# One-hot table lookups extended to ten (stage, group) pairs, with a smaller product ring, a new batch and transpose schedule, and paced gathers

A Trainium2 kernel in raw Bass, reviewed for correctness before it was run.

## The reference

~~~python
import numpy as np
import jax
import jax.numpy as jnp
def _softmax(x, axis=-1):
    return jax.nn.softmax(x, axis=axis)
def _gelu(x):
    return jax.nn.gelu(x, approximate=True)
def _silu(x):
    return jax.nn.silu(x)
def _sigmoid(x):
    return jax.nn.sigmoid(x)
def _layernorm(x, axis=-1, eps=1e-05):
    m = jnp.mean(x, axis=axis, keepdims=True)
    v = jnp.var(x, axis=axis, keepdims=True)
    return (x - m) / jnp.sqrt(v + eps)
def _scatter_add(tgt, idx, src, axis=0):
    return tgt.at[idx].add(src)
def _segment_sum(src, seg, n):
    return jax.ops.segment_sum(src, seg, n)
kernel_name = 'mk_dlrm_tower_d1_rec_r8_ffe6a9'
def setup_inputs(seed: int=0):
    np.random.seed(seed)
    _w = jnp.asarray
    def _rec_inputs():
        import jax
        import jax.numpy as jnp
        _tk = jax.random.key(seed)
        dense_ctx = jax.random.normal(jax.random.fold_in(_tk, 190), (1024, 16), jnp.float32)
        ids = jnp.stack([jax.random.randint(jax.random.fold_in(_tk, 200 + f), (1024,), 0, v, jnp.int32) for f, v in enumerate([1250, 1250, 1000, 125000, 12500, 12500, 1250, 125000, 125000, 1000, 1000, 12500, 12500, 12500, 1000, 1000, 1000, 1000, 1250, 1000, 1000, 1250, 1250, 1000, 1000, 12500, 12500, 1000, 1250, 12500, 1000, 1250])], axis=1)
        tbl_0 = 0.05 * jax.random.normal(jax.random.fold_in(_tk, 500 + 0), (1250, 64), jnp.float32)
        tbl_1 = 0.05 * jax.random.normal(jax.random.fold_in(_tk, 500 + 1), (1250, 64), jnp.float32)
        tbl_2 = 0.05 * jax.random.normal(jax.random.fold_in(_tk, 500 + 2), (1000, 64), jnp.float32)
        tbl_3 = 0.05 * jax.random.normal(jax.random.fold_in(_tk, 500 + 3), (125000, 64), jnp.float32)
        tbl_4 = 0.05 * jax.random.normal(jax.random.fold_in(_tk, 500 + 4), (12500, 64), jnp.float32)
        tbl_5 = 0.05 * jax.random.normal(jax.random.fold_in(_tk, 500 + 5), (12500, 64), jnp.float32)
        tbl_6 = 0.05 * jax.random.normal(jax.random.fold_in(_tk, 500 + 6), (1250, 64), jnp.float32)
        tbl_7 = 0.05 * jax.random.normal(jax.random.fold_in(_tk, 500 + 7), (125000, 64), jnp.float32)
        tbl_8 = 0.05 * jax.random.normal(jax.random.fold_in(_tk, 500 + 8), (125000, 64), jnp.float32)
        tbl_9 = 0.05 * jax.random.normal(jax.random.fold_in(_tk, 500 + 9), (1000, 64), jnp.float32)
        tbl_10 = 0.05 * jax.random.normal(jax.random.fold_in(_tk, 500 + 10), (1000, 64), jnp.float32)
        tbl_11 = 0.05 * jax.random.normal(jax.random.fold_in(_tk, 500 + 11), (12500, 64), jnp.float32)
        tbl_12 = 0.05 * jax.random.normal(jax.random.fold_in(_tk, 500 + 12), (12500, 64), jnp.float32)
        tbl_13 = 0.05 * jax.random.normal(jax.random.fold_in(_tk, 500 + 13), (12500, 64), jnp.float32)
        tbl_14 = 0.05 * jax.random.normal(jax.random.fold_in(_tk, 500 + 14), (1000, 64), jnp.float32)
        tbl_15 = 0.05 * jax.random.normal(jax.random.fold_in(_tk, 500 + 15), (1000, 64), jnp.float32)
        tbl_16 = 0.05 * jax.random.normal(jax.random.fold_in(_tk, 500 + 16), (1000, 64), jnp.float32)
        tbl_17 = 0.05 * jax.random.normal(jax.random.fold_in(_tk, 500 + 17), (1000, 64), jnp.float32)
        tbl_18 = 0.05 * jax.random.normal(jax.random.fold_in(_tk, 500 + 18), (1250, 64), jnp.float32)
        tbl_19 = 0.05 * jax.random.normal(jax.random.fold_in(_tk, 500 + 19), (1000, 64), jnp.float32)
        tbl_20 = 0.05 * jax.random.normal(jax.random.fold_in(_tk, 500 + 20), (1000, 64), jnp.float32)
        tbl_21 = 0.05 * jax.random.normal(jax.random.fold_in(_tk, 500 + 21), (1250, 64), jnp.float32)
        tbl_22 = 0.05 * jax.random.normal(jax.random.fold_in(_tk, 500 + 22), (1250, 64), jnp.float32)
        tbl_23 = 0.05 * jax.random.normal(jax.random.fold_in(_tk, 500 + 23), (1000, 64), jnp.float32)
        tbl_24 = 0.05 * jax.random.normal(jax.random.fold_in(_tk, 500 + 24), (1000, 64), jnp.float32)
        tbl_25 = 0.05 * jax.random.normal(jax.random.fold_in(_tk, 500 + 25), (12500, 64), jnp.float32)
        tbl_26 = 0.05 * jax.random.normal(jax.random.fold_in(_tk, 500 + 26), (12500, 64), jnp.float32)
        tbl_27 = 0.05 * jax.random.normal(jax.random.fold_in(_tk, 500 + 27), (1000, 64), jnp.float32)
        tbl_28 = 0.05 * jax.random.normal(jax.random.fold_in(_tk, 500 + 28), (1250, 64), jnp.float32)
        tbl_29 = 0.05 * jax.random.normal(jax.random.fold_in(_tk, 500 + 29), (12500, 64), jnp.float32)
        tbl_30 = 0.05 * jax.random.normal(jax.random.fold_in(_tk, 500 + 30), (1000, 64), jnp.float32)
        tbl_31 = 0.05 * jax.random.normal(jax.random.fold_in(_tk, 500 + 31), (1250, 64), jnp.float32)
        _rk = jax.random.fold_in(_tk, 7)
        W_top1 = 0.0441942 * jax.random.normal(jax.random.fold_in(_tk, 801), (512, 512), jnp.float32)
        W_top2 = 0.0441942 * jax.random.normal(jax.random.fold_in(_tk, 802), (512, 256), jnp.float32)
        W_top3 = 0.0625 * jax.random.normal(jax.random.fold_in(_tk, 803), (256, 1), jnp.float32)
        b_top1 = jnp.zeros((512,), jnp.float32)
        b_top2 = jnp.zeros((256,), jnp.float32)
        return (dense_ctx, ids, tbl_0, tbl_1, tbl_2, tbl_3, tbl_4, tbl_5, tbl_6, tbl_7, tbl_8, tbl_9, tbl_10, tbl_11, tbl_12, tbl_13, tbl_14, tbl_15, tbl_16, tbl_17, tbl_18, tbl_19, tbl_20, tbl_21, tbl_22, tbl_23, tbl_24, tbl_25, tbl_26, tbl_27, tbl_28, tbl_29, tbl_30, tbl_31, W_top1, b_top1, W_top2, b_top2, W_top3)
    dense_ctx, ids, tbl_0, tbl_1, tbl_2, tbl_3, tbl_4, tbl_5, tbl_6, tbl_7, tbl_8, tbl_9, tbl_10, tbl_11, tbl_12, tbl_13, tbl_14, tbl_15, tbl_16, tbl_17, tbl_18, tbl_19, tbl_20, tbl_21, tbl_22, tbl_23, tbl_24, tbl_25, tbl_26, tbl_27, tbl_28, tbl_29, tbl_30, tbl_31, W_top1, b_top1, W_top2, b_top2, W_top3 = _rec_inputs()
    def _L0_rec_setup():
        import jax, jax.numpy as jnp
        import numpy as np
        BATCH = 256
        NUM_FIELDS = 32
        EMBED = 64
        NPAIRS = NUM_FIELDS * (NUM_FIELDS - 1) // 2
        ROW, COL = np.triu_indices(NUM_FIELDS, k=1)
        ROW = jnp.asarray(ROW)
        COL = jnp.asarray(COL)
        key = jax.random.key(seed)
        k1, k2 = jax.random.split(key)
        emb_inputs = jax.random.normal(k1, (BATCH, NUM_FIELDS, EMBED), dtype=jnp.float32)
        fan_in = NPAIRS * EMBED
        fan_out = EMBED * EMBED
        std = float(np.sqrt(2.0 / (fan_in + fan_out)))
        kernel = jax.random.normal(k2, (EMBED, NPAIRS, EMBED), dtype=jnp.float32) * std
        return {'emb_inputs': emb_inputs, 'kernel': kernel}
    _L0_rec_all = _L0_rec_setup()
    _L0_rec_in = {k: v for k, v in _L0_rec_all.items() if k in ('kernel',)}
    del _L0_rec_all
    return {'dense_ctx': dense_ctx, 'ids': ids, 'tbl_0': tbl_0, 'tbl_1': tbl_1, 'tbl_2': tbl_2, 'tbl_3': tbl_3, 'tbl_4': tbl_4, 'tbl_5': tbl_5, 'tbl_6': tbl_6, 'tbl_7': tbl_7, 'tbl_8': tbl_8, 'tbl_9': tbl_9, 'tbl_10': tbl_10, 'tbl_11': tbl_11, 'tbl_12': tbl_12, 'tbl_13': tbl_13, 'tbl_14': tbl_14, 'tbl_15': tbl_15, 'tbl_16': tbl_16, 'tbl_17': tbl_17, 'tbl_18': tbl_18, 'tbl_19': tbl_19, 'tbl_20': tbl_20, 'tbl_21': tbl_21, 'tbl_22': tbl_22, 'tbl_23': tbl_23, 'tbl_24': tbl_24, 'tbl_25': tbl_25, 'tbl_26': tbl_26, 'tbl_27': tbl_27, 'tbl_28': tbl_28, 'tbl_29': tbl_29, 'tbl_30': tbl_30, 'tbl_31': tbl_31, 'W_top1': W_top1, 'b_top1': b_top1, 'W_top2': W_top2, 'b_top2': b_top2, 'W_top3': W_top3, 'L0_rec_kernel': _L0_rec_in['kernel']}
def reference(dense_ctx, ids, tbl_0, tbl_1, tbl_2, tbl_3, tbl_4, tbl_5, tbl_6, tbl_7, tbl_8, tbl_9, tbl_10, tbl_11, tbl_12, tbl_13, tbl_14, tbl_15, tbl_16, tbl_17, tbl_18, tbl_19, tbl_20, tbl_21, tbl_22, tbl_23, tbl_24, tbl_25, tbl_26, tbl_27, tbl_28, tbl_29, tbl_30, tbl_31, W_top1, b_top1, W_top2, b_top2, W_top3, L0_rec_kernel):
    import jax
    import jax.numpy as jnp
    def _L0_rec_ref(emb_inputs, kernel):
        import jax, jax.numpy as jnp
        import numpy as np
        BATCH = 256
        NUM_FIELDS = 32
        EMBED = 64
        NPAIRS = NUM_FIELDS * (NUM_FIELDS - 1) // 2
        ROW, COL = np.triu_indices(NUM_FIELDS, k=1)
        ROW = jnp.asarray(ROW)
        COL = jnp.asarray(COL)
        p = emb_inputs[:, ROW]
        q = emb_inputs[:, COL]
        kp = jnp.einsum('bpj,ipj->bpi', p, kernel)
        outputs = jnp.sum(kp * q, axis=-1)
        return outputs[:, None, :]
    e = jnp.stack([tbl_0[ids[:, 0]], tbl_1[ids[:, 1]], tbl_2[ids[:, 2]], tbl_3[ids[:, 3]], tbl_4[ids[:, 4]], tbl_5[ids[:, 5]], tbl_6[ids[:, 6]], tbl_7[ids[:, 7]], tbl_8[ids[:, 8]], tbl_9[ids[:, 9]], tbl_10[ids[:, 10]], tbl_11[ids[:, 11]], tbl_12[ids[:, 12]], tbl_13[ids[:, 13]], tbl_14[ids[:, 14]], tbl_15[ids[:, 15]], tbl_16[ids[:, 16]], tbl_17[ids[:, 17]], tbl_18[ids[:, 18]], tbl_19[ids[:, 19]], tbl_20[ids[:, 20]], tbl_21[ids[:, 21]], tbl_22[ids[:, 22]], tbl_23[ids[:, 23]], tbl_24[ids[:, 24]], tbl_25[ids[:, 25]], tbl_26[ids[:, 26]], tbl_27[ids[:, 27]], tbl_28[ids[:, 28]], tbl_29[ids[:, 29]], tbl_30[ids[:, 30]], tbl_31[ids[:, 31]]], axis=1)
    z = _L0_rec_ref(e, L0_rec_kernel)
    z = z.reshape(z.shape[0], -1)
    h = jnp.concatenate([z, dense_ctx], axis=1)
    h = jnp.maximum(h @ W_top1 + b_top1, 0.0)
    h = jnp.maximum(h @ W_top2 + b_top2, 0.0)
    y = h @ W_top3
    return y
_drawn_inputs = setup_inputs
def setup_inputs(seed=0):
    import zlib
    import numpy as np
    out = dict(_drawn_inputs(seed))
    spreads = {'b_top1': (0.0, 0.1), 'b_top2': (0.0, 0.1)}
    factors = {'tbl_0': 8.0,
     'tbl_1': 8.0,
     'tbl_2': 8.0,
     'tbl_3': 8.0,
     'tbl_4': 8.0,
     'tbl_5': 8.0,
     'tbl_6': 8.0,
     'tbl_7': 8.0,
     'tbl_8': 8.0,
     'tbl_9': 8.0,
     'tbl_10': 8.0,
     'tbl_11': 8.0,
     'tbl_12': 8.0,
     'tbl_13': 8.0,
     'tbl_14': 8.0,
     'tbl_15': 8.0,
     'tbl_16': 8.0,
     'tbl_17': 8.0,
     'tbl_18': 8.0,
     'tbl_19': 8.0,
     'tbl_20': 8.0,
     'tbl_21': 8.0,
     'tbl_22': 8.0,
     'tbl_23': 8.0,
     'tbl_24': 8.0,
     'tbl_25': 8.0,
     'tbl_26': 8.0,
     'tbl_27': 8.0,
     'tbl_28': 8.0,
     'tbl_29': 8.0,
     'tbl_30': 8.0,
     'tbl_31': 8.0,
     'L0_rec_kernel': 8.0}
    for name, (base, spread) in spreads.items():
        noise = np.random.default_rng([zlib.crc32(name.encode()), seed]).standard_normal(out[name].shape)
        drawn = base * np.exp(spread * noise) if base else spread * noise
        out[name] = jnp.asarray(drawn.astype(out[name].dtype))
    for name, factor in factors.items():
        out[name] = (out[name] * factor).astype(out[name].dtype)
    return out
~~~

## The kernel before

This version passed the check below.

~~~python
import numpy as np
import concourse.bass as bass
import concourse.mybir as mybir
F32 = mybir.dt.float32
I32 = mybir.dt.int32
ALU = mybir.AluOpType
ACT = mybir.ActivationFunctionType
BATCH, FIELDS, EMBED, DENSE = 1024, 32, 64, 16
HID1, HID2 = 512, 256
P = 128
HALVES = 2
ROWS = BATCH // HALVES
BLOCKS = BATCH // P
GROUPS = FIELDS // 2
FOURS = FIELDS // 4
TILES = FIELDS * (FIELDS - 1) // 4
SLOTS = TILES // 2
FC = (2 * TILES + DENSE) // P
CHUNK_TILES = P // 2
N1, N2 = HID1 // P, HID2 // P
K_LOAD = 8
K_AHEAD = 3
KP_RING = 3
PROD_RING = 12
LAG = 4
RAW_RING = 4
WIDTH = 256
STAGES = (1, 1, 1, 1)
LAST = len(STAGES) - 1
STAGES_PER_HALF = ROWS // WIDTH
BATCH_UNITS = (5, 6, 5)
MIX0_ODD, GROUP_AT, MIX0_EVEN, MIX1_AT, MIX1_RING = 0, 1, 2 * GROUPS + 1, 2 * GROUPS + 2, 4
PLACES = MIX1_AT + MIX1_RING
def mixed_fields(m, i):
    if m % 2 == 0:
        return (4 * m, 4 * m + 3) if i == 0 else (4 * m + 1, 4 * m + 3)
    return (4 * m + 2, 4 * m + 1) if i == 0 else (4 * m + 2, 4 * m)
def slot_order():
    order = []
    for k in range(2, GROUPS):
        for a in range(2 * (k // 2)):
            order.append(((2 * a, (k, None)), (2 * a + 1, (k, None))))
        if k >= 5 and (k % 4 == 1 or k == GROUPS - 1):
            m = 2 * ((k - 5) // 4) if k < GROUPS - 1 else FOURS - 2
            order.append(((4 * m, (2 * m + 1, None)), (4 * m + 1, (0, m))))
            order.append(((4 * m + 4, (0, m + 1)), (4 * m + 5, (2 * m + 3, None))))
            if m % 4 == 2:
                order.append(((4 * m - 6, (1, m - 2)), (4 * m - 1, (1, m - 1))))
                order.append(((4 * m + 2, (1, m)), (4 * m + 7, (1, m + 1))))
    return order
SLOT = slot_order()
assert len(SLOT) == SLOTS
assert all(a[0] % 2 == 0 and b[0] % 2 == 1 for a, b in SLOT)
def partners(tile):
    factor, m = tile[1]
    return (2 * factor, 2 * factor + 1) if m is None else mixed_fields(m, factor)
TILE = [tile for slot in SLOT for tile in slot]
assert len({frozenset((tile[0], f)) for tile in TILE for f in partners(tile)}) == 2 * TILES
def group_place(st, k):
    return GROUP_AT + GROUPS * (st % 2) + k
def mixed_place(i, m):
    if i == 0:
        return MIX0_ODD if m % 2 else MIX0_EVEN
    return MIX1_AT + m % MIX1_RING
def factor_place(st, tile):
    factor, m = tile[1]
    return group_place(st, factor) if m is None else mixed_place(factor, m)
def groups_of(tile):
    owner, (factor, m) = tile
    return [owner // 2, factor] if m is None else [owner // 2, 2 * m, 2 * m + 1]
LOOKUP = (0, 2, 4)
SMALL, SMALL_C = 1000, 8
HOT_UNITS = 2 * SMALL_C * WIDTH // (2 * ROWS)
DENSE_AT = 24
UNIT_SLOTS = ROWS // WIDTH
UNIT = [(st, s) for st in range(len(STAGES)) for s in range(0, SLOTS, UNIT_SLOTS)]
UNITS = len(UNIT)
CHUNK_UNITS = CHUNK_TILES // (2 * UNIT_SLOTS)
def unit_slots(u):
    return range(UNIT[u][1], UNIT[u][1] + UNIT_SLOTS)
def unit_at(st, s):
    return (st * SLOTS + s) // UNIT_SLOTS
def batches():
    out = []
    for st in range(len(STAGES)):
        for c in range(0, SLOTS // UNIT_SLOTS, CHUNK_UNITS):
            first, end = c, min(c + CHUNK_UNITS, SLOTS // UNIT_SLOTS)
            for n in BATCH_UNITS:
                out.append((st, unit_at(st, 0) + first, min(n, end - first)))
                first += out[-1][2]
            assert first == end
    return out
BATCHES = batches()
BATCH_OF = [b for b, (st, u, n) in enumerate(BATCHES) for i in range(n)]
def batch_tiles(b):
    st, first, n = BATCHES[b]
    return [(2 * s + q, u, i, q) for u in range(first, first + n) for i, s in enumerate(unit_slots(u))
            for q in range(2)]
def summed_behind(b):
    st, first, n = BATCHES[b + 1]
    return first + min(LAG, n) - 1
def chunk_end(st, c):
    t = min((c + 1) * CHUNK_TILES, TILES) - 1
    return BATCH_OF[unit_at(st, t // 2)]
def mix_unit(st, m):
    k = min(2 * m + 2, GROUPS - 1)
    return unit_at(st, next(s for s in range(SLOTS) if SLOT[s][0][1] == (k, None))) + 2
def mixed_free(st, m):
    places = [mixed_place(i, m) for i in range(2)]
    before = [u for u in range(mix_unit(st, m)) for s in unit_slots(u) for tile in SLOT[s]
              if tile[1][1] is not None and mixed_place(*tile[1]) in places]
    return max(before) + 1 if before else 0
def gather_order():
    gathers, events = [], []
    for st, n in enumerate(STAGES):
        for k in range(0, GROUPS, n):
            first = len(gathers)
            if st or k not in LOOKUP:
                gathers += [(g, st) for g in range(k, k + n)]
            events.append((st, k, n, range(first, len(gathers))))
    return gathers, events
GATHER, EVENT = gather_order()
EVENT_OF = [e for e, (st, k, n, raws) in enumerate(EVENT) for r in raws]
def lookup_of(e):
    st, k, n, raws = EVENT[e]
    return LOOKUP.index(k) if st == 0 and k in LOOKUP else None
def group_event(st, k):
    return next(e for e, (s, first, n, raws) in enumerate(EVENT) if s == st and first <= k < first + n)
TRANSPOSE_AT = [0, 0, 0, 1, 2, 3, 7, 9, 13, 16, 20, 23, 28, 31, 36, 41, 43, 47, 52, 57, 61, 62, 66, 71, 74, 77, 82,
                87, 90, 93, 98, 103, 105, 109, 114, 119, 123, 124, 128, 133, 136, 139, 144, 149, 152, 155, 160, 165,
                167, 171, 176, 181, 185, 186, 190, 195, 198, 201, 206, 211, 214, 217, 222, 227]
assert len(TRANSPOSE_AT) == len(EVENT)
assert all(TRANSPOSE_AT[group_event(UNIT[u][0], g)] <= u
           for u in range(UNITS) for s in unit_slots(u) for tile in SLOT[s] for g in groups_of(tile))
def events_at(u):
    return [e for e in range(len(EVENT)) if TRANSPOSE_AT[e] == u]
def fours_at(u):
    return [m for m in range(FOURS) if mix_unit(UNIT[u][0], m) == u]
def feature_place(t, n):
    c, i = divmod(t, CHUNK_TILES)
    return c, 32 * (i % 4) + 2 * (i // 4) + n
def dense_row(n):
    used = 2 * (TILES - (FC - 1) * CHUNK_TILES) // 4
    return 32 * (n // (32 - used)) + used + n % (32 - used)
def pairwise_tower(nc, dense, ids, hot_ids, row_no, small, tables, kd, ident_in, sel_in, w1, b1, w2, b2, w3, out):
    from contextlib import ExitStack
    ctx = ExitStack()
    with ctx:
        def sb(name, shape, dt=F32):
            return ctx.enter_context(nc.sbuf_tensor(name, shape, dt))
        def sem(name):
            return ctx.enter_context(nc.semaphore(name))
        ids_sb = sb("ids_sb", [P, BLOCKS, FIELDS], I32)
        raw = sb("raw", [P, RAW_RING, 2, 2, EMBED])
        pair = sb("pair", [P, PLACES, WIDTH])
        k_sb = sb("k_sb", [P, SLOTS, P])
        prod = sb("prod", [P, PROD_RING, 2, ROWS])
        z_sb = sb("z_sb", [P, FC, BATCH])
        w3_sb = sb("w3_sb", [P, N2, 32])
        hot_ids_sb = sb("hot_ids_sb", [P, len(LOOKUP), 2 * WIDTH], I32)
        row_sb = sb("row_sb", [P, SMALL_C])
        b1_sb = sb("b1_sb", [P, N1])
        b2_sb = sb("b2_sb", [P, N2])
        ident = sb("ident", [P, P])
        ones_sel = sb("ones_sel", [P, 64])
        T_SLOTS = len(LOOKUP) * 2 * SMALL_C * EMBED // P
        table_sb = k_sb[:, SLOTS - T_SLOTS:SLOTS, :].rearrange("p a n -> p (a n)").rearrange(
            "p (i n c e) -> p i n c e", i=len(LOOKUP), n=2, c=SMALL_C)
        def hot(i, c):
            return prod[:, HOT_UNITS * i + c // 2, c % 2, :]
        W_SLOTS = (FC * HID1 + N1 * HID2) // P
        w1_sb = k_sb[:, 0:FC * N1, :].rearrange("p (c a) n -> p c (a n)", c=FC)
        w2_sb = k_sb[:, FC * N1:W_SLOTS, :].rearrange("p (c a) n -> p c (a n)", c=N1)
        h1_sb = prod[:, 0:4, :, :].rearrange("p (h a) b n -> p h (a b) n", h=HALVES)
        h2_sb = prod[:, 4:6, :, :]
        y_sb = prod[:, 6, 0, :]
        kp = [ctx.enter_context(nc.psum_tensor(f"kp{i}", [P, 2, ROWS], F32)) for i in range(KP_RING)]
        z_ps = ctx.enter_context(nc.psum_tensor("z_ps", [P, WIDTH], F32))
        tr_ps = ctx.enter_context(nc.psum_tensor("tr_ps", [P, ROWS], F32))
        K_LOADS = [(j, min(j + K_LOAD, SLOTS)) for j in range(0, SLOTS, K_LOAD)]
        ids_in = sem("ids_in")
        ids_rest_in = sem("ids_rest_in")
        consts_in = sem("consts_in")
        row_no_in = sem("row_no_in")
        hot_ids_in = [sem(f"hot_ids_in{i}") for i in range(len(LOOKUP))]
        table_in = [sem(f"table_in{i}") for i in range(len(LOOKUP))]
        hot_ready = sem("hot_ready")
        raw_in = [sem(f"raw_in{i}") for i in range(RAW_RING)]
        k_in = [sem(f"k_in{j}") for j in range(len(K_LOADS))]
        weights_in = sem("weights_in")
        dense_in = sem("dense_in")
        transposed = sem("transposed")
        evacuated = sem("evacuated")
        mixed_copied = sem("mixed_copied")
        mixed_in = [sem(f"mixed_in{i}") for i in range(MIX1_RING)]
        kp_done = sem("kp_done")
        prod_done = sem("prod_done")
        reduced = sem("reduced")
        z_out = sem("z_out")
        z_last = sem("z_last")
        mlp_done = sem("mlp_done")
        mlp_out = sem("mlp_out")
        y_stored = sem("y_stored")
        MLP = [(1, h, n) for h in range(HALVES) for n in range(N1)]
        MLP += [(2, h, n) for h in range(HALVES) for n in range(N2)] + [(3, 0, 0)]
        def mlp_at(layer, h, n):
            return MLP.index((layer, h, n))
        def mixed_use(st, m):
            return st * (FOURS // MIX1_RING) + m // MIX1_RING
        block = ctx.enter_context(nc.Block())
        @block.sync
        def _(sp):
            def load_k(j):
                first, end = K_LOADS[j]
                sp.dma_start(k_sb[:, first:end, :], kd[:, first:end, :]).then_inc(k_in[j], 16)
            def mix_across(st, m):
                sp.wait_ge(evacuated, group_event(st, 2 * m) + 1)
                if mixed_free(st, m):
                    sp.wait_ge(prod_done, mixed_free(st, m))
                low, high = slice(0, 64), slice(64, 128)
                to, of = (low, high) if m % 2 == 0 else (high, low)
                sp.dma_start(pair[to, mixed_place(1, m), :], pair[of, group_place(st, 2 * m), :]).then_inc(mixed_in[m % MIX1_RING], 16)
            def load_hot_ids(i):
                sp.dma_start(hot_ids_sb[:, i, :],
                             hot_ids[i:i + 1, :].broadcast_to([P, 2 * WIDTH])).then_inc(hot_ids_in[i], 16)
            def load_tables(i):
                sp.dma_start(table_sb[:, i, :, :, :], small[:, i, :, :, :]).then_inc(table_in[i], 16)
            load_hot_ids(0)
            sp.dma_start(row_sb[:, :], row_no).then_inc(row_no_in, 16)
            load_tables(0)
            load_hot_ids(1)
            load_tables(1)
            load_k(0)
            load_hot_ids(2)
            load_tables(2)
            for j in range(1, K_AHEAD):
                load_k(j)
            for u in range(UNITS):
                st, s = UNIT[u]
                for m in fours_at(u):
                    mix_across(st, m)
                if u == DENSE_AT:
                    sp.wait_ge(kp_done, u + 1)
                    sp.dma_start(z_sb[:, FC - 1, :], dense).then_inc(dense_in, 16)
                j = s // K_LOAD
                if st == 0 and s % K_LOAD == 0 and j + K_AHEAD < len(K_LOADS):
                    sp.wait_ge(kp_done, u + 1)
                    load_k(j + K_AHEAD)
                if st == LAST and s == W_SLOTS:
                    sp.wait_ge(kp_done, u)
                    sp.dma_start(w1_sb, w1).then_inc(weights_in, 16)
                    sp.dma_start(w2_sb, w2).then_inc(weights_in, 16)
                    sp.dma_start(w3_sb[:, :, :], w3).then_inc(weights_in, 16)
                    sp.dma_start(b1_sb[:, :], b1).then_inc(weights_in, 16)
                    sp.dma_start(b2_sb[:, :], b2).then_inc(weights_in, 16)
        @block.gpsimd
        def _(pool):
            pool.wait_ge(ids_in, 16)
            for r, (g, b) in enumerate(GATHER):
                if b and not GATHER[r - 1][1]:
                    pool.wait_ge(ids_rest_in, 16)
                if r >= RAW_RING and EVENT_OF[r - RAW_RING] != (EVENT_OF[r - RAW_RING - 1] if r > RAW_RING else None):
                    pool.wait_ge(transposed, EVENT_OF[r - RAW_RING] + 1)
                for i in range(2):
                    for n in range(2):
                        f = 2 * g + n
                        nc.gpsimd.indirect_dma_start(
                            raw[:, r % RAW_RING, i, n, :], None, tables[f],
                            bass.IndirectOffsetOnAxis(ap=ids_sb[:, 2 * b + i, f:f + 1], axis=0),
                        ).then_inc(raw_in[r % RAW_RING], 16)
        @block.scalar
        def _(act):
            act.dma_start(ids_sb[:, 0:WIDTH // P, :], ids[:, 0:WIDTH // P, :]).then_inc(ids_in, 16)
            act.dma_start(ident[:, :], ident_in).then_inc(consts_in, 16)
            act.dma_start(ones_sel[:, :], sel_in).then_inc(consts_in, 16)
            act.dma_start(ids_sb[:, WIDTH // P:, :], ids[:, WIDTH // P:, :]).then_inc(ids_rest_in, 16)
            def evacuate(e):
                st, k, n, raws = EVENT[e]
                if st >= 2 and k == 0:
                    act.wait_ge(prod_done, unit_at(st - 1, 0))
                act.wait_ge(transposed, e + 1)
                nc.scalar.activation(pair[:, group_place(st, k):group_place(st, k) + n, :],
                                     tr_ps[:, 0:n * WIDTH].rearrange("p (n w) -> p n w", n=n),
                                     ACT.Copy).then_inc(evacuated, 1)
            def mix_copies(st, m):
                act.wait_ge(evacuated, group_event(st, 2 * m + 1) + 1)
                if mixed_free(st, m):
                    act.wait_ge(prod_done, mixed_free(st, m))
                a, b = mixed_place(0, m), mixed_place(1, m)
                k = group_place(st, 2 * m)
                one, both = (slice(0, 64), slice(64, 128)) if m % 2 == 0 else (slice(64, 128), slice(0, 64))
                nc.scalar.activation(pair[one, a, :], pair[one, k, :], ACT.Copy).then_inc(mixed_copied, 1)
                nc.scalar.activation(pair[both, a:b + 1:b - a, :],
                                     pair[both, k + 1:k + 2, :].broadcast_to([64, 2, WIDTH]),
                                     ACT.Copy).then_inc(mixed_copied, 1)
            def features_out(st, c):
                act.wait_ge(reduced, chunk_end(st, c) + 1)
                nc.scalar.activation(z_sb[:, c, st * WIDTH:(st + 1) * WIDTH], z_ps[:, :], ACT.Copy).then_inc(z_out, 1)
            for u in range(UNITS):
                st, s = UNIT[u]
                for c in range(FC - 1):
                    if u == summed_behind(chunk_end(st, c)) + 1:
                        features_out(st, c)
                for e in events_at(u):
                    evacuate(e)
                for m in fours_at(u):
                    mix_copies(st, m)
            act.wait_ge(weights_in, 5 * 16)
            for i in range(len(MLP)):
                layer, h, n = MLP[i]
                src = kp[(UNITS + i) % KP_RING]
                act.wait_ge(mlp_done, i + 1)
                if i == 0:
                    act.wait_ge(reduced, len(BATCHES))
                if layer == 1:
                    nc.scalar.activation(h1_sb[:, h, n, :], src[:, 0, :], ACT.Relu,
                                         bias=b1_sb[:, n:n + 1]).then_inc(mlp_out, 1)
                elif layer == 2:
                    nc.scalar.activation(h2_sb[:, h, n, :], src[:, 0, :], ACT.Relu,
                                         bias=b2_sb[:, n:n + 1]).then_inc(mlp_out, 1)
                else:
                    nc.scalar.activation(y_sb[0:64, :], src[0:64, 0, :], ACT.Copy).then_inc(mlp_out, 1)
            act.wait_ge(mlp_out, len(MLP))
            act.dma_start(out, y_sb[0:64:32, :]).then_inc(y_stored, 16)
            act.wait_ge(y_stored, 16)
        @block.vector
        def _(dve):
            def add_dense(st):
                dve.wait_ge(reduced, chunk_end(st, FC - 1) + 1)
                dve.wait_ge(dense_in, 16)
                last = z_sb[:, FC - 1, st * WIDTH:(st + 1) * WIDTH]
                nc.vector.tensor_tensor(last, z_ps[:, :], last, ALU.add).then_inc(z_last, 1)
            def wait_factors(st, tiles):
                for owner, (k, m) in tiles:
                    if m is None:
                        dve.wait_ge(evacuated, group_event(st, k) + 1)
                    else:
                        dve.wait_ge(mixed_copied, 2 * (st * FOURS + m + 1))
                        if k == 1:
                            dve.wait_ge(mixed_in[m % MIX1_RING], 16 * (mixed_use(st, m) + 1))
            dve.wait_ge(row_no_in, 16)
            for i in range(len(LOOKUP)):
                dve.wait_ge(hot_ids_in[i], 16)
                for c in range(SMALL_C):
                    nc.vector.tensor_scalar(hot(i, c), hot_ids_sb[:, i, :], row_sb[:, c:c + 1], None,
                                            ALU.is_equal).then_inc(hot_ready, 1)
            for u in range(UNITS):
                st, s = UNIT[u]
                if u < PROD_RING and u % HOT_UNITS == 0:
                    dve.wait_ge(transposed, group_event(0, LOOKUP[u // HOT_UNITS]) + 1)
                if st and u == summed_behind(chunk_end(st - 1, FC - 1)) + 1:
                    add_dense(st - 1)
                if u >= PROD_RING and BATCH_OF[u - PROD_RING] != BATCH_OF[u - PROD_RING - 1]:
                    dve.wait_ge(reduced, BATCH_OF[u - PROD_RING] + 1)
                tiles = [tile for x in unit_slots(u) for tile in SLOT[x]]
                if len({factor_place(st, tile) for tile in tiles}) == 1:
                    wait_factors(st, tiles[:1])
                    place = factor_place(st, tiles[0])
                    dve.wait_ge(kp_done, u + 1)
                    nc.vector.tensor_tensor(
                        prod[:, u % PROD_RING, :, :].rearrange("p q (i n) -> p (q i) n", i=UNIT_SLOTS),
                        kp[u % KP_RING][:, :, :].rearrange("p q (i n) -> p (q i) n", i=UNIT_SLOTS),
                        pair[:, place:place + 1, :].broadcast_to([P, 2 * UNIT_SLOTS, WIDTH]),
                        ALU.mult).then_inc(prod_done, 1)
                else:
                    wait_factors(st, tiles)
                    dve.wait_ge(kp_done, u + 1)
                    for i in range(UNIT_SLOTS):
                        a, b = [factor_place(st, tile) for tile in tiles[2 * i:2 * i + 2]]
                        last = nc.vector.tensor_tensor(prod[:, u % PROD_RING, :, i * WIDTH:(i + 1) * WIDTH],
                                                       kp[u % KP_RING][:, :, i * WIDTH:(i + 1) * WIDTH],
                                                       pair[:, a:b + 1:b - a, :], ALU.mult)
                    last.then_inc(prod_done, 1)
            add_dense(LAST)
        @block.tensor
        def _(pe):
            pe.wait_ge(consts_in, 2 * 16)
            def transpose_event(e):
                st, k, n, raws = EVENT[e]
                if e:
                    pe.wait_ge(evacuated, e)
                lookup = lookup_of(e)
                if lookup is not None:
                    pe.wait_ge(table_in[lookup], 16)
                    for c in range(SMALL_C):
                        pe.wait_ge(hot_ready, SMALL_C * lookup + c + 1)
                        for i in range(2):
                            last = nc.tensor.matmul(tr_ps[64 * i:64 * i + 64, 0:WIDTH], table_sb[:, lookup, i, c, :],
                                                    hot(lookup, c)[:, i * WIDTH:(i + 1) * WIDTH],
                                                    start=(c == 0), stop=(c == SMALL_C - 1), skip_group_check=True)
                for r in raws:
                    g, b = GATHER[r]
                    pe.wait_ge(raw_in[r % RAW_RING], (r // RAW_RING + 1) * 4 * 16)
                    for i in range(2):
                        to = (g - k) * WIDTH + i * P
                        last = nc.tensor.transpose(tr_ps[:, to:to + P],
                                                   raw[:, r % RAW_RING, i, :, :].rearrange("p a n -> p (a n)"),
                                                   ident[:, :])
                last.then_inc(transposed, 1)
            def products(u):
                st, s = UNIT[u]
                if u >= KP_RING:
                    pe.wait_ge(prod_done, u - KP_RING + 1)
                for i, x in enumerate(unit_slots(u)):
                    if st == 0 and x % K_LOAD == 0:
                        pe.wait_ge(k_in[x // K_LOAD], 16)
                    for q in range(2):
                        owner = SLOT[x][q][0]
                        rows = slice(64 * q, 64 * q + 64)
                        pe.wait_ge(evacuated, group_event(st, owner // 2) + 1)
                        last = nc.tensor.matmul(kp[u % KP_RING][:, q, i * WIDTH:(i + 1) * WIDTH], k_sb[rows, x, :],
                                                pair[rows, group_place(st, owner // 2), :],
                                                start=True, stop=True)
                last.then_inc(kp_done, 1)
            def reductions(b):
                st, first, n = BATCHES[b]
                tiles = batch_tiles(b)
                c = tiles[0][0] // CHUNK_TILES
                if tiles[0][0] == 0 and st:
                    pe.wait_ge(z_last, st)
                elif tiles[0][0] and tiles[0][0] % CHUNK_TILES == 0:
                    pe.wait_ge(z_out, st * (FC - 1) + c)
                pe.wait_ge(prod_done, first + n)
                for t, u, i, q in tiles:
                    g = t % 4
                    col = 2 * ((t % CHUNK_TILES) // 4)
                    last = nc.tensor.matmul(z_ps[32 * g:32 * g + 32, :], ones_sel[:, 30 - col:62 - col],
                                            prod[:, u % PROD_RING, q, i * WIDTH:(i + 1) * WIDTH],
                                            start=(t % CHUNK_TILES < 4),
                                            stop=(t % CHUNK_TILES >= CHUNK_TILES - 4 or t >= TILES - 4),
                                            skip_group_check=True)
                last.then_inc(reduced, 1)
            def mlp_step(i):
                layer, h, n = MLP[i]
                after = (h + 1) * STAGES_PER_HALF
                if i < KP_RING:
                    pe.wait_ge(prod_done, UNITS + i - KP_RING + 1)
                else:
                    pe.wait_ge(mlp_out, i - KP_RING + 1)
                dst = kp[(UNITS + i) % KP_RING]
                if layer == 1:
                    for c in range(FC):
                        if c < FC - 1:
                            pe.wait_ge(z_out, (after - 1) * (FC - 1) + c + 1)
                        else:
                            pe.wait_ge(z_last, after)
                        last = nc.tensor.matmul(dst[:, 0, :], w1_sb[:, c, n * P:(n + 1) * P],
                                                z_sb[:, c, h * ROWS:(h + 1) * ROWS],
                                                start=(c == 0), stop=(c == FC - 1))
                elif layer == 2:
                    for c in range(N1):
                        pe.wait_ge(mlp_out, mlp_at(1, h, c) + 1)
                        last = nc.tensor.matmul(dst[:, 0, :], w2_sb[:, c, n * P:(n + 1) * P], h1_sb[:, h, c, :],
                                                start=(c == 0), stop=(c == N1 - 1))
                else:
                    for c in range(N2):
                        for half in range(HALVES):
                            pe.wait_ge(mlp_out, mlp_at(2, half, c) + 1)
                            last = nc.tensor.matmul(dst[32 * half:32 * half + 32, 0, :], w3_sb[:, c, :],
                                                    h2_sb[:, half, c, :], start=(c == 0), stop=(c == N2 - 1),
                                                    skip_group_check=True)
                last.then_inc(mlp_done, 1)
            for u in range(UNITS):
                for e in events_at(u):
                    transpose_event(e)
                products(u)
                b = BATCH_OF[u]
                if b and u == summed_behind(b - 1):
                    reductions(b - 1)
            pe.wait_ge(weights_in, 5 * 16)
            mlp_step(0)
            reductions(len(BATCHES) - 1)
            for i in range(1, len(MLP)):
                mlp_step(i)
def kernel(**inputs):
    import numpy as _np
    import concourse.bacc as _bacc
    from concourse import mybir as _mybir
    from concourse.bass_utils import run_bass_kernel_spmd as _run
    tables = [_np.asarray(inputs[f"tbl_{f}"]) for f in range(FIELDS)]
    small = [f for f in range(FIELDS) if tables[f].shape[0] == SMALL][:2 * len(LOOKUP)]
    others = [f for f in range(FIELDS) if f not in small]
    field_at = [small.pop(0) if i // 2 in LOOKUP else others.pop(0) for i in range(FIELDS)]
    tables = [tables[f] for f in field_at]
    small = _np.zeros((2 * len(LOOKUP), P * SMALL_C, EMBED), _np.float32)
    for i in range(len(LOOKUP)):
        for n in range(2):
            small[2 * i + n, 0:SMALL] = tables[2 * LOOKUP[i] + n]
    small = small.reshape(len(LOOKUP), 2, P, SMALL_C, EMBED).transpose(2, 0, 1, 3, 4)
    pair_no = {}
    for r in range(FIELDS):
        for c in range(r + 1, FIELDS):
            pair_no[(r, c)] = len(pair_no)
    pairs = len(pair_no)
    kin = _np.asarray(inputs["L0_rec_kernel"])
    k_order = _np.zeros((SLOTS, 2, 2), _np.int64)
    w1_rows = _np.zeros((FC, P), _np.int64)
    for s in range(SLOTS):
        for q in range(2):
            owner = SLOT[s][q][0]
            for n, partner in enumerate(partners(SLOT[s][q])):
                first, second = field_at[owner], field_at[partner]
                p = pair_no[(min(first, second), max(first, second))]
                k_order[s, owner % 2, n] = p if first < second else pairs + p
                w1_rows[feature_place(2 * s + q, n)] = p
    dense = _np.asarray(inputs["dense_ctx"])
    dense_rows = _np.zeros((P, BATCH), dense.dtype)
    for n in range(DENSE):
        w1_rows[FC - 1, dense_row(n)] = pairs + n
        dense_rows[dense_row(n)] = dense[:, n]
    kt = _np.concatenate([kin.transpose(2, 1, 0), kin], axis=1)
    kt = kt[:, k_order.reshape(-1), :].reshape(EMBED, SLOTS, 2, 2, EMBED)
    kd = kt.transpose(2, 0, 1, 3, 4).reshape(P, SLOTS, P)
    w1 = _np.asarray(inputs["W_top1"])[w1_rows.reshape(-1)].reshape(FC, P, HID1).transpose(1, 0, 2)
    w2 = _np.asarray(inputs["W_top2"]).reshape(N1, P, HID2).transpose(1, 0, 2)
    w3 = _np.zeros((P, N2, 32), _np.float32)
    w3[:, :, 0] = _np.asarray(inputs["W_top3"]).reshape(N2, P).transpose(1, 0)
    b1 = _np.asarray(inputs["b_top1"]).reshape(N1, P).transpose(1, 0)
    b2 = _np.asarray(inputs["b_top2"]).reshape(N2, P).transpose(1, 0)
    ids_in = _np.asarray(inputs["ids"])[:, field_at]
    ids = ids_in.reshape(BLOCKS, P, FIELDS).transpose(1, 0, 2)
    hot_ids = _np.stack([ids_in[0:WIDTH, 2 * k:2 * k + 2].transpose(1, 0).reshape(-1) for k in LOOKUP])
    row_no = _np.arange(P * SMALL_C, dtype=_np.float32).reshape(P, SMALL_C)
    sel = _np.zeros((P, 64), _np.float32)
    sel[0:64, 30] = 1.0
    sel[64:128, 31] = 1.0
    arrays = {"dense": dense_rows, "ids": ids, "hot_ids": hot_ids, "row_no": row_no, "small": small, "ident": _np.eye(P, dtype=_np.float32), "sel": sel}
    for f in range(FIELDS):
        arrays[f"tbl_{f}"] = tables[f]
    arrays.update(kd=kd, w1=w1, b1=b1, w2=w2, b2=b2, w3=w3)
    nc = _bacc.Bacc("TRN2", target_bir_lowering=False, num_devices=1)
    feed, ap = {}, {}
    for name, a in arrays.items():
        a = _np.ascontiguousarray(a)
        feed[f"in_{name}"] = a
        ap[name] = nc.dram_tensor(f"in_{name}", a.shape, _mybir.dt.from_np(a.dtype), kind="ExternalInput").ap()
    out = nc.dram_tensor("out_y", (HALVES, ROWS), _mybir.dt.float32, kind="ExternalOutput").ap()
    pairwise_tower(nc, ap["dense"], ap["ids"], ap["hot_ids"], ap["row_no"], ap["small"], [ap[f"tbl_{f}"] for f in range(FIELDS)], ap["kd"],
                   ap["ident"], ap["sel"], ap["w1"], ap["b1"], ap["w2"], ap["b2"], ap["w3"], out)
    r = _run(nc, [feed], core_ids=[0])
    return r.results[0]["out_y"].reshape(BATCH, 1)
~~~

## The change

The kernel replaces indirect gathers of the 1000-row tables with one-hot matmuls. The change extends this from three lookups in stage 0 to ten spread over all four stages, using eight small fields placed in groups 0, 2, 4 and 6. Later one-hots are built by VectorE between product units into a reused `hot_sb`, from ids reloaded into a four-slot ring; the tables they select from are kept in `late_table_sb`. The product ring shrinks to 8 units with even batches of 4. GpSimd runs short memsets between gather bursts to pace its descriptor work.

~~~diff
--- before.py
+++ after.py
@@ -20,16 +20,16 @@
 N1, N2 = HID1 // P, HID2 // P
 K_LOAD = 8
 K_AHEAD = 3
 KP_RING = 3
-PROD_RING = 12
-LAG = 4
+PROD_RING = 8
+LAG = 3
 RAW_RING = 4
 WIDTH = 256
 STAGES = (1, 1, 1, 1)
 LAST = len(STAGES) - 1
 STAGES_PER_HALF = ROWS // WIDTH
-BATCH_UNITS = (5, 6, 5)
+BATCH_UNITS = (4, 4, 4, 4)
 MIX0_ODD, GROUP_AT, MIX0_EVEN, MIX1_AT, MIX1_RING = 0, 1, 2 * GROUPS + 1, 2 * GROUPS + 2, 4
 PLACES = MIX1_AT + MIX1_RING
 def mixed_fields(m, i):
     if m % 2 == 0:
@@ -67,11 +67,16 @@
     return group_place(st, factor) if m is None else mixed_place(factor, m)
 def groups_of(tile):
     owner, (factor, m) = tile
     return [owner // 2, factor] if m is None else [owner // 2, 2 * m, 2 * m + 1]
-LOOKUP = (0, 2, 4)
+LOOKUP = ((0, 0), (0, 2), (0, 4), (0, 6), (1, 2), (1, 6), (2, 2), (2, 6), (3, 2), (3, 6))
+EARLY = 4
+SMALL_GROUPS = tuple(k for st, k in LOOKUP[:EARLY])
+LATE_GROUPS = tuple(k for st, k in LOOKUP[EARLY:EARLY + 2])
+assert all(LOOKUP[i][1] == LATE_GROUPS[i % 2] for i in range(EARLY, len(LOOKUP)))
 SMALL, SMALL_C = 1000, 8
 HOT_UNITS = 2 * SMALL_C * WIDTH // (2 * ROWS)
+BURST, REST, REST_COLS = 4, 4, 576
 DENSE_AT = 24
 UNIT_SLOTS = ROWS // WIDTH
 UNIT = [(st, s) for st in range(len(STAGES)) for s in range(0, SLOTS, UNIT_SLOTS)]
 UNITS = len(UNIT)
@@ -114,25 +119,33 @@
     gathers, events = [], []
     for st, n in enumerate(STAGES):
         for k in range(0, GROUPS, n):
             first = len(gathers)
-            if st or k not in LOOKUP:
+            if (st, k) not in LOOKUP:
                 gathers += [(g, st) for g in range(k, k + n)]
             events.append((st, k, n, range(first, len(gathers))))
     return gathers, events
 GATHER, EVENT = gather_order()
 EVENT_OF = [e for e, (st, k, n, raws) in enumerate(EVENT) for r in raws]
 def lookup_of(e):
     st, k, n, raws = EVENT[e]
-    return LOOKUP.index(k) if st == 0 and k in LOOKUP else None
+    return LOOKUP.index((st, k)) if (st, k) in LOOKUP else None
 def group_event(st, k):
     return next(e for e, (s, first, n, raws) in enumerate(EVENT) if s == st and first <= k < first + n)
-TRANSPOSE_AT = [0, 0, 0, 1, 2, 3, 7, 9, 13, 16, 20, 23, 28, 31, 36, 41, 43, 47, 52, 57, 61, 62, 66, 71, 74, 77, 82,
-                87, 90, 93, 98, 103, 105, 109, 114, 119, 123, 124, 128, 133, 136, 139, 144, 149, 152, 155, 160, 165,
-                167, 171, 176, 181, 185, 186, 190, 195, 198, 201, 206, 211, 214, 217, 222, 227]
+TRANSPOSE_AT = [0, 0, 0, 1, 2, 4, 7, 10, 11, 17, 23, 27, 31, 39, 43, 47, 51, 55, 62, 63, 64, 66, 69, 72, 73, 79, 85,
+                89, 93, 101, 105, 109, 113, 117, 124, 125, 126, 128, 131, 134, 135, 141, 147, 151, 155, 163, 167,
+                171, 175, 179, 186, 187, 188, 190, 193, 196, 197, 203, 209, 213, 217, 225, 229, 233]
 assert len(TRANSPOSE_AT) == len(EVENT)
 assert all(TRANSPOSE_AT[group_event(UNIT[u][0], g)] <= u
            for u in range(UNITS) for s in unit_slots(u) for tile in SLOT[s] for g in groups_of(tile))
+def look_event(i):
+    return group_event(*LOOKUP[i])
+def hot_units(i):
+    end = TRANSPOSE_AT[look_event(i)] - 1
+    first = max(end - 2 * SMALL_C, TRANSPOSE_AT[look_event(i - 1)] + 1)
+    return [first + c * (end - first) // SMALL_C for c in range(SMALL_C)]
+def hots_behind(u):
+    return [(i, c) for i in range(EARLY, len(LOOKUP)) for c, at in enumerate(hot_units(i)) if at == u]
 def events_at(u):
     return [e for e in range(len(EVENT)) if TRANSPOSE_AT[e] == u]
 def fours_at(u):
     return [m for m in range(FOURS) if mix_unit(UNIT[u][0], m) == u]
@@ -156,19 +169,28 @@
         k_sb = sb("k_sb", [P, SLOTS, P])
         prod = sb("prod", [P, PROD_RING, 2, ROWS])
         z_sb = sb("z_sb", [P, FC, BATCH])
         w3_sb = sb("w3_sb", [P, N2, 32])
-        hot_ids_sb = sb("hot_ids_sb", [P, len(LOOKUP), 2 * WIDTH], I32)
+        hot_ids_sb = sb("hot_ids_sb", [P, EARLY, 2 * WIDTH], I32)
+        hot_sb = sb("hot_sb", [P, SMALL_C, 2 * WIDTH])
+        late_table_sb = sb("late_table_sb", [P, len(LATE_GROUPS), 2, SMALL_C, EMBED])
+        rest_sb = sb("rest_sb", [P, REST_COLS])
         row_sb = sb("row_sb", [P, SMALL_C])
         b1_sb = sb("b1_sb", [P, N1])
         b2_sb = sb("b2_sb", [P, N2])
         ident = sb("ident", [P, P])
         ones_sel = sb("ones_sel", [P, 64])
-        T_SLOTS = len(LOOKUP) * 2 * SMALL_C * EMBED // P
-        table_sb = k_sb[:, SLOTS - T_SLOTS:SLOTS, :].rearrange("p a n -> p (a n)").rearrange(
-            "p (i n c e) -> p i n c e", i=len(LOOKUP), n=2, c=SMALL_C)
+        T_SLOTS = EARLY * 2 * SMALL_C * EMBED // P
+        early_table_sb = k_sb[:, SLOTS - T_SLOTS:SLOTS, :].rearrange("p a n -> p (a n)").rearrange(
+            "p (i n c e) -> p i n c e", i=EARLY, n=2, c=SMALL_C)
+        def table(i, n, c):
+            return early_table_sb[:, i, n, c, :] if i < EARLY else late_table_sb[:, i % 2, n, c, :]
         def hot(i, c):
-            return prod[:, HOT_UNITS * i + c // 2, c % 2, :]
+            if i < 2:
+                return prod[:, HOT_UNITS * i + c // 2, c % 2, :]
+            if i == 3:
+                return z_sb[:, c // 2, c % 2 * ROWS:(c % 2 + 1) * ROWS]
+            return hot_sb[:, c, :]
         W_SLOTS = (FC * HID1 + N1 * HID2) // P
         w1_sb = k_sb[:, 0:FC * N1, :].rearrange("p (c a) n -> p c (a n)", c=FC)
         w2_sb = k_sb[:, FC * N1:W_SLOTS, :].rearrange("p (c a) n -> p c (a n)", c=N1)
         h1_sb = prod[:, 0:4, :, :].rearrange("p (h a) b n -> p h (a b) n", h=HALVES)
@@ -181,10 +203,12 @@
         ids_in = sem("ids_in")
         ids_rest_in = sem("ids_rest_in")
         consts_in = sem("consts_in")
         row_no_in = sem("row_no_in")
-        hot_ids_in = [sem(f"hot_ids_in{i}") for i in range(len(LOOKUP))]
-        table_in = [sem(f"table_in{i}") for i in range(len(LOOKUP))]
+        hot_ids_in = [sem(f"hot_ids_in{i}") for i in range(EARLY)]
+        table_in = [sem(f"table_in{i}") for i in range(EARLY)]
+        late_tables_in = sem("late_tables_in")
+        rested = sem("rested")
         hot_ready = sem("hot_ready")
         raw_in = [sem(f"raw_in{i}") for i in range(RAW_RING)]
         k_in = [sem(f"k_in{j}") for j in range(len(K_LOADS))]
         weights_in = sem("weights_in")
@@ -220,29 +244,40 @@
                 low, high = slice(0, 64), slice(64, 128)
                 to, of = (low, high) if m % 2 == 0 else (high, low)
                 sp.dma_start(pair[to, mixed_place(1, m), :], pair[of, group_place(st, 2 * m), :]).then_inc(mixed_in[m % MIX1_RING], 16)
             def load_hot_ids(i):
-                sp.dma_start(hot_ids_sb[:, i, :],
-                             hot_ids[i:i + 1, :].broadcast_to([P, 2 * WIDTH])).then_inc(hot_ids_in[i], 16)
+                sp.dma_start(hot_ids_sb[:, i % EARLY, :],
+                             hot_ids[i:i + 1, :].broadcast_to([P, 2 * WIDTH])).then_inc(hot_ids_in[i % EARLY], 16)
             def load_tables(i):
-                sp.dma_start(table_sb[:, i, :, :, :], small[:, i, :, :, :]).then_inc(table_in[i], 16)
+                sp.dma_start(early_table_sb[:, i, :, :, :], small[:, i, :, :, :]).then_inc(table_in[i], 16)
             load_hot_ids(0)
             sp.dma_start(row_sb[:, :], row_no).then_inc(row_no_in, 16)
             load_tables(0)
             load_hot_ids(1)
             load_tables(1)
             load_k(0)
             load_hot_ids(2)
             load_tables(2)
-            for j in range(1, K_AHEAD):
+            load_k(1)
+            load_hot_ids(3)
+            load_tables(3)
+            for j in range(2, K_AHEAD):
                 load_k(j)
             for u in range(UNITS):
                 st, s = UNIT[u]
                 for m in fours_at(u):
                     mix_across(st, m)
+                for i in range(EARLY, len(LOOKUP)):
+                    if u == hot_units(i)[0] - 6:
+                        sp.wait_ge(hot_ready, SMALL_C * (i - EARLY + 1))
+                        sp.wait_ge(kp_done, u + 1)
+                        load_hot_ids(i)
                 if u == DENSE_AT:
                     sp.wait_ge(kp_done, u + 1)
                     sp.dma_start(z_sb[:, FC - 1, :], dense).then_inc(dense_in, 16)
+                    for n, k in enumerate(LATE_GROUPS):
+                        sp.dma_start(late_table_sb[:, n, :, :, :],
+                                     small[:, SMALL_GROUPS.index(k), :, :, :]).then_inc(late_tables_in, 16)
                 j = s // K_LOAD
                 if st == 0 and s % K_LOAD == 0 and j + K_AHEAD < len(K_LOADS):
                     sp.wait_ge(kp_done, u + 1)
                     load_k(j + K_AHEAD)
@@ -254,8 +289,11 @@
                     sp.dma_start(b1_sb[:, :], b1).then_inc(weights_in, 16)
                     sp.dma_start(b2_sb[:, :], b2).then_inc(weights_in, 16)
         @block.gpsimd
         def _(pool):
+            def rest():
+                for i in range(REST):
+                    nc.gpsimd.memset(rest_sb[:, :], 0.0).then_inc(rested, 1)
             pool.wait_ge(ids_in, 16)
             for r, (g, b) in enumerate(GATHER):
                 if b and not GATHER[r - 1][1]:
                     pool.wait_ge(ids_rest_in, 16)
@@ -267,8 +305,10 @@
                         nc.gpsimd.indirect_dma_start(
                             raw[:, r % RAW_RING, i, n, :], None, tables[f],
                             bass.IndirectOffsetOnAxis(ap=ids_sb[:, 2 * b + i, f:f + 1], axis=0),
                         ).then_inc(raw_in[r % RAW_RING], 16)
+                        if r < len(GATHER) - 1 and (2 * i + n + 1) % BURST == 0:
+                            rest()
         @block.scalar
         def _(act):
             act.dma_start(ids_sb[:, 0:WIDTH // P, :], ids[:, 0:WIDTH // P, :]).then_inc(ids_in, 16)
             act.dma_start(ident[:, :], ident_in).then_inc(consts_in, 16)
@@ -337,18 +377,23 @@
                     else:
                         dve.wait_ge(mixed_copied, 2 * (st * FOURS + m + 1))
                         if k == 1:
                             dve.wait_ge(mixed_in[m % MIX1_RING], 16 * (mixed_use(st, m) + 1))
+            def make_hot(i, c):
+                if c == 0:
+                    dve.wait_ge(hot_ids_in[i % EARLY], (i // EARLY + 1) * 16)
+                    if i >= EARLY:
+                        dve.wait_ge(transposed, look_event(i - 1 if i > EARLY else 2) + 1)
+                nc.vector.tensor_scalar(hot(i, c), hot_ids_sb[:, i % EARLY, :], row_sb[:, c:c + 1], None,
+                                        ALU.is_equal).then_inc(hot_ready, 1)
             dve.wait_ge(row_no_in, 16)
-            for i in range(len(LOOKUP)):
-                dve.wait_ge(hot_ids_in[i], 16)
+            for i in range(EARLY):
                 for c in range(SMALL_C):
-                    nc.vector.tensor_scalar(hot(i, c), hot_ids_sb[:, i, :], row_sb[:, c:c + 1], None,
-                                            ALU.is_equal).then_inc(hot_ready, 1)
+                    make_hot(i, c)
             for u in range(UNITS):
                 st, s = UNIT[u]
                 if u < PROD_RING and u % HOT_UNITS == 0:
-                    dve.wait_ge(transposed, group_event(0, LOOKUP[u // HOT_UNITS]) + 1)
+                    dve.wait_ge(transposed, look_event(u // HOT_UNITS) + 1)
                 if st and u == summed_behind(chunk_end(st - 1, FC - 1)) + 1:
                     add_dense(st - 1)
                 if u >= PROD_RING and BATCH_OF[u - PROD_RING] != BATCH_OF[u - PROD_RING - 1]:
                     dve.wait_ge(reduced, BATCH_OF[u - PROD_RING] + 1)
@@ -370,8 +415,10 @@
                         last = nc.vector.tensor_tensor(prod[:, u % PROD_RING, :, i * WIDTH:(i + 1) * WIDTH],
                                                        kp[u % KP_RING][:, :, i * WIDTH:(i + 1) * WIDTH],
                                                        pair[:, a:b + 1:b - a, :], ALU.mult)
                     last.then_inc(prod_done, 1)
+                for i, c in hots_behind(u):
+                    make_hot(i, c)
             add_dense(LAST)
         @block.tensor
         def _(pe):
             pe.wait_ge(consts_in, 2 * 16)
@@ -380,13 +427,16 @@
                 if e:
                     pe.wait_ge(evacuated, e)
                 lookup = lookup_of(e)
                 if lookup is not None:
-                    pe.wait_ge(table_in[lookup], 16)
+                    if lookup < EARLY:
+                        pe.wait_ge(table_in[lookup], 16)
+                    else:
+                        pe.wait_ge(late_tables_in, len(LATE_GROUPS) * 16)
                     for c in range(SMALL_C):
                         pe.wait_ge(hot_ready, SMALL_C * lookup + c + 1)
                         for i in range(2):
-                            last = nc.tensor.matmul(tr_ps[64 * i:64 * i + 64, 0:WIDTH], table_sb[:, lookup, i, c, :],
+                            last = nc.tensor.matmul(tr_ps[64 * i:64 * i + 64, 0:WIDTH], table(lookup, i, c),
                                                     hot(lookup, c)[:, i * WIDTH:(i + 1) * WIDTH],
                                                     start=(c == 0), stop=(c == SMALL_C - 1), skip_group_check=True)
                 for r in raws:
                     g, b = GATHER[r]
@@ -477,17 +527,17 @@
     import concourse.bacc as _bacc
     from concourse import mybir as _mybir
     from concourse.bass_utils import run_bass_kernel_spmd as _run
     tables = [_np.asarray(inputs[f"tbl_{f}"]) for f in range(FIELDS)]
-    small = [f for f in range(FIELDS) if tables[f].shape[0] == SMALL][:2 * len(LOOKUP)]
+    small = [f for f in range(FIELDS) if tables[f].shape[0] == SMALL][:2 * EARLY]
     others = [f for f in range(FIELDS) if f not in small]
-    field_at = [small.pop(0) if i // 2 in LOOKUP else others.pop(0) for i in range(FIELDS)]
+    field_at = [small.pop(0) if i // 2 in SMALL_GROUPS else others.pop(0) for i in range(FIELDS)]
     tables = [tables[f] for f in field_at]
-    small = _np.zeros((2 * len(LOOKUP), P * SMALL_C, EMBED), _np.float32)
-    for i in range(len(LOOKUP)):
+    small = _np.zeros((2 * EARLY, P * SMALL_C, EMBED), _np.float32)
+    for i in range(EARLY):
         for n in range(2):
-            small[2 * i + n, 0:SMALL] = tables[2 * LOOKUP[i] + n]
-    small = small.reshape(len(LOOKUP), 2, P, SMALL_C, EMBED).transpose(2, 0, 1, 3, 4)
+            small[2 * i + n, 0:SMALL] = tables[2 * SMALL_GROUPS[i] + n]
+    small = small.reshape(EARLY, 2, P, SMALL_C, EMBED).transpose(2, 0, 1, 3, 4)
     pair_no = {}
     for r in range(FIELDS):
         for c in range(r + 1, FIELDS):
             pair_no[(r, c)] = len(pair_no)
@@ -518,9 +568,10 @@
     b1 = _np.asarray(inputs["b_top1"]).reshape(N1, P).transpose(1, 0)
     b2 = _np.asarray(inputs["b_top2"]).reshape(N2, P).transpose(1, 0)
     ids_in = _np.asarray(inputs["ids"])[:, field_at]
     ids = ids_in.reshape(BLOCKS, P, FIELDS).transpose(1, 0, 2)
-    hot_ids = _np.stack([ids_in[0:WIDTH, 2 * k:2 * k + 2].transpose(1, 0).reshape(-1) for k in LOOKUP])
+    hot_ids = _np.stack([ids_in[st * WIDTH:(st + 1) * WIDTH, 2 * k:2 * k + 2].transpose(1, 0).reshape(-1)
+                         for st, k in LOOKUP])
     row_no = _np.arange(P * SMALL_C, dtype=_np.float32).reshape(P, SMALL_C)
     sel = _np.zeros((P, 64), _np.float32)
     sel[0:64, 30] = 1.0
     sel[64:128, 31] = 1.0
~~~

## The check

The check is the build for the chip, then a run in the instruction-level simulator with its race detector on. The run must end, and the outputs must be finite and agree with the reference within bounds. The ways it can end:

A. it passes
B. a data race: two accesses to the same memory (SBUF, PSUM or DRAM) that nothing orders, a PSUM bank conflict among them
C. a semaphore race: a wait that different increments can meet, or an increment or clear that is not ordered with a wait and can change what the wait sees
D. deadlock or hang: instructions wait on each other for ever, whether the build finds the cycle, the simulator stops, or the run times out
E. NaN or inf turns up in an output or on the way
F. wrong values: finite, but they differ from the reference by more than the check allows
G. a read of memory that was never written or still holds another tile's data, or an access out of bounds
H. the build refuses the kernel: no space, an operand or instruction that the hardware rules do not allow, or a check of the builder such as low-precision accumulation
I. the chip stops the program with an error

## The review, before the run

**Product ring of 8.** VectorE rewrites slot `u % 8` after `dve.wait_ge(reduced, BATCH_OF[u - PROD_RING] + 1)`.
- A full batch starting at unit f is reduced after `products(f+6)`, which needs `prod_done` ≥ f+4. VectorE blocks only at f+8, so there is no cycle.
- The last chunk of a stage has 14 units, split 4, 4, 4, 2. Batch 14 (units 56–59) is reduced at 61 and needed at 64. Batch 15 (60–61) is reduced at 64 and needed at 68. Batch 16 is reduced at 68, after `z_last` from unit 65, and needed at 70.
- `h1_sb`, `h2_sb` and `y_sb` use slots 0–6, and ScalarE first waits for `reduced` = 64.

**Transpose schedule.** The list has 64 monotone entries. Stage 0 first needs groups 2 to 15 at units 0, 1, 2, 4, 7, 10, 13, 17, 23, 28, 33, 39, 46, 53. The entries are 0, 1, 2, 4, 7, 10, 11, 17, 23, 27, 31, 39, 43, 47. Later stages also hold, so the assert passes. Each mix unit comes after its odd group's event, for example 9 at 17 before 25.

**Early one-hots.**
- Lookups 0 and 1 sit in prod 0–3 and 4–7. They are released at units 0 and 4 by `look_event(u // HOT_UNITS) + 1`.
- Lookup 2 uses `hot_sb`.
- Lookup 3 fills all of `z_sb` and is read at unit 7. The dense DMA waits for `kp_done` ≥ 25, and the first `features_out` waits for `reduced` ≥ 4, produced after `products(18)`. Both follow the reads in PE order.

**Late one-hots.** `hot_units` gives 45–59, 63–67, 107–121, 125–129, 169–183 and 187–191. The consuming events are at 62, 69, 124, 131, 186 and 193.
- Order is increasing in i and c, so `SMALL_C * lookup + c + 1` names the right one-hot.
- Reuse of `hot_sb` waits for `transposed` of the previous lookup. For i=5 that is 19, supplied at PE unit 62, while VectorE is at 63.
- The PE wait of 48 at unit 69 is met by VectorE unit 67, which needs only `products(67)`.

**Id ring.** Reloads are issued at 39, 57, 101, 119, 163 and 181 after `hot_ready` ≥ 8, 16, 24, 32, 40 and 48. Each value proves that the slot's previous reader has finished and its earlier 16-count wait has passed. No two loads share a semaphore in flight, and the waits of 16, 32 and 48 are unambiguous.

**Tables.** The early tables now take `k_sb` slots 92–123. `load_k(11)` first overwrites them at unit 32 after `kp_done` ≥ 33, well after event 6. The two late DMAs give 32 on `late_tables_in`, which is the PE wait. `i % 2` matches `LATE_GROUPS`, and `SMALL_GROUPS.index` picks rows 1 and 3.

**Gathers.** 54 remain, one per event. The raw ring waits on `EVENT_OF[r - RAW_RING]`, and the counts of 64 per use are intact.

**Host data.** Thirteen tables have 1000 rows and eight are needed. The 24 other fields fill 12 groups. `hot_ids` takes the stage's rows in field-major order, matching `i * WIDTH`. Rows past 1000 are zero.

**Space.** SBUF comes to about 192,824 bytes per partition. The Trainium skill's SBUF page gives roughly 208 KiB usable. PSUM is unchanged.

**Least trusted place.** `rest()` issues four back-to-back `memset`s to the same `rest_sb` with no wait, and nothing waits on `rested`. These are same-engine write-after-write. The Trainium skill's GPSIMD page says each core serves its own 16 partitions and starts the next instruction after its share of the current one. No core therefore touches another's bytes, and nobody reads the buffer. Only a detector that demands a semaphore between same-engine writes would object.

Chances: A 82%, B 8%, C 2%, D 3%, E 0.5%, F 2%, G 1%, H 1%, I 0.5%.

Forecast: A

## The result

The version failed with a data race.

~~~text
RaceCondition: Single-core race (core 0)
WRITE(rest_sb) without proper synchronization with prior op WRITE(rest_sb) which is Pool instruction #9, but this WRITE is only synchronized with Pool instructions through #4.
Prior Instruction I-227 :  PL Memset out=[dt.float32@rest_sb_set:[[576, 128], [1, 576]]] mode=Const constant=0  update:S[rested]++1
Current Instruction I-228 :  PL Memset out=[dt.float32@rest_sb_set:[[576, 128], [1, 576]]] mode=Const constant=0  update:S[rested]++1
~~~

## The repair

A later version passed the same check. Against the failing version:

~~~diff
--- before.py
+++ after.py
@@ -290,8 +290,9 @@
                     sp.dma_start(b2_sb[:, :], b2).then_inc(weights_in, 16)
         @block.gpsimd
         def _(pool):
-            def rest():
+            def rest(n):
                 for i in range(REST):
+                    pool.wait_ge(rested, REST * n + i)
                     nc.gpsimd.memset(rest_sb[:, :], 0.0).then_inc(rested, 1)
             pool.wait_ge(ids_in, 16)
             for r, (g, b) in enumerate(GATHER):
@@ -306,8 +307,9 @@
                             raw[:, r % RAW_RING, i, n, :], None, tables[f],
                             bass.IndirectOffsetOnAxis(ap=ids_sb[:, 2 * b + i, f:f + 1], axis=0),
                         ).then_inc(raw_in[r % RAW_RING], 16)
-                        if r < len(GATHER) - 1 and (2 * i + n + 1) % BURST == 0:
-                            rest()
+                        done = 4 * r + 2 * i + n + 1
+                        if done % BURST == 0 and done < 4 * len(GATHER):
+                            rest(done // BURST - 1)
         @block.scalar
         def _(act):
             act.dma_start(ids_sb[:, 0:WIDTH // P, :], ids[:, 0:WIDTH // P, :]).then_inc(ids_in, 16)
~~~

## Why

The failing lines are in the GpSimd block:

`for i in range(REST):`
`nc.gpsimd.memset(rest_sb[:, :], 0.0).then_inc(rested, 1)`

With `REST = 4`, each call of `rest()` issues four memsets over the same `rest_sb`, all 128 partitions and 576 columns. Each one increments `rested`, but no engine in that version waits on `rested`. The increments announce completion to nobody.

The detector therefore sees two writes to the same bytes from one engine. Program order puts the second after the first, but no wait shows that the first has finished. The message names exactly this pair: "PL Memset" I-227 and "PL Memset" I-228, both to `rest_sb`, both with `update:S[rested]++1`. It says the later one "is only synchronized with Pool instructions through #4", while the earlier one is Pool instruction #9. The detector does not count issue order on one queue as synchronisation here.

The adjacent instruction numbers fit two consecutive memsets of one burst. Which burst it was, and what the Pool numbers #4 and #9 map to, is not counted out here.

The gap is not limited to one burst. The first memset of a later burst is not ordered by any wait on `rested` after the last memset of the burst before. Between them stand four indirect DMAs and, at times, waits on `ids_rest_in` or `transposed`. Those semaphores are raised by other work, not by the memsets.

The repair adds one line that matters: `pool.wait_ge(rested, REST * n + i)`. Before memset i of burst n, exactly `REST * n + i` memsets have been issued. The wait thus asks for all of them to have completed. `rested` has no other incrementer, and at most one memset is in flight, so each value has one meaning. The first wait is for 0 and passes at once. Because the count runs across bursts, the case i = 0 closes the gap between bursts too.

The parameter n must be the burst number, and the new call supplies it. `done` counts the indirect DMAs issued, four per gather index, so at each multiple of `BURST = 4`, `done // BURST - 1` equals r. The new condition selects the same places as the old one. A burst follows every gather index r except the last: with 54 gathers, that is r = 0 to 52, 53 bursts and 212 memsets. The rewritten condition only serves the numbering.

The wait puts a real order on the writes, so it does not merely hide the pair from the detector. It has no effect on any output, since nothing reads `rest_sb`.

The smaller product ring, the batch and transpose schedules, the ten lookups, the id ring and the late tables are not touched by the repair, and the later version passed. They have nothing to do with this failure.

Not settled: what the added waits do to the pacing of the gathers, and whether separate buffers for the memsets would also satisfy the detector (not run).

## On a chip

Probably only the checker objects. By the GPSIMD page of the Trainium skill, each core works on its own 16 partitions and starts an instruction as soon as it has finished its share of the one before, and its stale-data hazard concerns a read of partitions another core wrote; by the code, both memsets write the same zeros and nothing reads `rest_sb`. No chip run is shown.

## The review in hindsight

The review found the exact place, called it the least trusted, and stated the two facts that make the fault: `memset`s to the same `rest_sb` "with no wait, and nothing waits on `rested`". It then chose A and gave B only 8%.

The sentence "Only a detector that demands a semaphore between same-engine writes would object." held. What went wrong is the step from it to A: this detector was taken, unchecked, as probably not of that kind. The argument about cores and their own partitions answers whether a chip would be harmed. The check asks whether something orders two accesses to the same memory.

The code gave a hint. Where ScalarE depends on its own earlier result, the kernel waits on its own semaphore: `act.wait_ge(evacuated, group_event(st, 2 * m + 1) + 1)` in `mix_copies`, and `act.wait_ge(mlp_out, len(MLP))` before the output DMA. Elsewhere, reused slots such as those of `prod`, `hot_sb` and `raw` are rewritten only after a consumer's semaphore. `rest_sb` has no consumer, so no consumer's semaphore stood between its writes.

The safe findings on the rings, schedules and tables are consistent with the later version's pass.

## What to carry to other kernels

A scratch buffer that nobody reads can still fail this race detector: two GpSimd memsets to the same bytes were reported as a race because no wait covered the first. The detector does not treat every same-engine pair this way, since the accumulating matmuls of `reductions` write the same PSUM bytes with no wait between them in versions that passed. When a change adds dummy or pacing instructions, look for the wait that matches each `then_inc`; a semaphore that is only incremented orders nothing. Judge separately whether the chip would be harmed and whether the checker will object, since an argument that settles the first does not settle the second.
